# A change to a kernel

A Trainium2 kernel in raw Bass for eight cores. Each change is traced through the code before it is run; then its result is given, and at the end why.

## The inputs

The reference program's inputs, by name, type and shape, before any split over the cores:

~~~text
L0_attn_x: float32 [4, 1024, 128]
L0_attn_wq: float32 [128, 128]
L0_attn_bq: float32 [128]
L0_attn_wk: float32 [128, 128]
L0_attn_bk: float32 [128]
L0_attn_wv: float32 [128, 128]
L0_attn_bv: float32 [128]
L0_attn_wo: float32 [128, 128]
L0_attn_bo: float32 [128]
L0_ffn_W1: float32 [128, 512]
L0_ffn_b1: float32 [512]
L0_ffn_W2: float32 [512, 128]
L0_ffn_b2: float32 [128]
L1_attn_W_Q: float32 [128, 1024]
L1_attn_W_K: float32 [128, 1024]
L1_attn_W_V: float32 [128, 1024]
L1_attn_gn_weight: float32 [128]
L1_attn_gn_bias: float32 [128]
L1_ffn_cn_w1: float32 [128, 128]
L1_ffn_cn_b1: float32 [128]
L1_ffn_cn_w2: float32 [128, 64]
L1_ffn_cn_b2: float32 [64]
L1_ffn_cn_w3: float32 [64, 32]
L1_ffn_cn_b3: float32 [32]
L1_ffn_cn_w4: float32 [32, 1]
L1_ffn_cn_b4: float32 [1]
L1_ffn_gc_w1: float32 [128, 64]
L1_ffn_gc_b1: float32 [64]
L1_ffn_gc_w2: float32 [64, 32]
L1_ffn_gc_b2: float32 [32]
L1_ffn_gc_w3: float32 [32, 1]
L1_ffn_gc_b3: float32 [1]
L1_ffn_adaptive_range: float32 [1]
~~~

## The kernel

This version passes the check below. Parts that the changes do not touch are left out, as marked.

~~~python
from contextlib import ExitStack
import numpy as np
import concourse.bass as bass
from concourse import mybir
F32 = mybir.dt.float32
F32R = mybir.dt.float32r
BF16 = mybir.dt.bfloat16
ALU = mybir.AluOpType
ACT = mybir.ActivationFunctionType
AX = mybir.AxisListType
CORES = 8
BATCHES = 4
BATCH, SEQ, DIM = 1, 1024, 128
TOKENS = BATCH * SEQ
P = 128
N = 512
CPT = N // P
TILES = TOKENS // N
CHUNKS = TOKENS // P
CPB = SEQ // P
OWN = CPB // 2
EPS = 1e-5
START = 1
HEADS, HD = 16, 8
GH = 4
GROUPS = HEADS // GH
SHIFTS = 2
TERMS = 4
ROWS = 2 * TERMS * HD
PAIRS = HEADS // 2
VW = HD + 1
INTER = 512
RHEADS = 8
ROPE_DIM = 64
GAMMA = 0.96875
GN = 16
GW = DIM // GN
BASE_COUPLING = 0.1
CYCLES = 3
class Count:
    def __init__(self, base=0):
        self.base, self.n = base, 0
    def next(self):
        self.n += 1
        return self.base + self.n
def wait_apart(engine, sem, value, passed):
    engine.wait_ge(sem, value)
    engine.sem_inc(passed, 1)
def attend(nc, io, held):
    UQ = N // P
# ... lines 51 to 57 stand in the diff
    OUT_AT, FLIP_AT, SPREAD_AT = 1, 2, 4
    QUERY, KEY = 0, 1
    SIDES = ((KEY, 0), (KEY, 1), (QUERY, 1), (QUERY, 0))
    PLACED = [(i, j) for j in range(GROUPS) for i in range(3)] + [(3, j) for j in range(GROUPS)]
    FIRST = 3
    BETWEEN = [("place", 3), ("place", 4), ("place", 5), ("value", 0), ("place", 6), ("place", 7), ("place", 8), ("value", 1)]
# ... lines 64 to 76 stand in the diff
        identf, attended = held["ident"], held["attended"]
        w, bias = sb("a_w", [P, 5, P]), sb("a_bias", [P, 4])
        early = sb("b_early", [P, 12, N])
        cos, sin = (early[:, 2 * i:2 * i + 2].rearrange("p k n -> p (k n)") for i in range(2))
        xt = sb("a_xt", [P, 2, N])
        ones = sb("a_ones", [1, P])
        cos_part, sin_part = early[:, 4:6], early[:, 6:8]
        turned = early[:, 8:12]
        high, low = sb("a_high", [P, len(SIDES), N], F32R), sb("a_low", [P, len(SIDES), N], F32R)
        place = sb("a_place", [P, 2, 2, GROUPS * P], F32R)
        unit_rows, kept_rows = sb("a_unit_rows", [P, 2]), sb("a_kept_rows", [P, 2])
        q, k_ = sb("b_q", [P, PAIRS, SEQ], F32R), sb("b_k", [P, PAIRS, SEQ], F32R)
        v = sb("b_v", [P, CPB, HEADS, VW])
# ... lines 90 to 96 stand in the diff
        by_token = sb("b_by_token", [P, 2, UQ, GH])
        outs, inverses = sb("b_outs", [P, 2, N]), xt
        x_loaded = [sem(f"a_x_loaded{k}") for k in range(2)]
        angles_loaded = [sem(f"a_angles_loaded{k}") for k in range(2)]
        weights_loaded = [sem(f"a_weights_loaded{z}") for z in range(2)]
        value_weights_loaded, bias_loaded = sem("a_value_weights_loaded"), sem("a_bias_loaded")
        ident_loaded, sums_loaded = sem("a_ident_loaded"), sem("a_sums_loaded")
        cleared, place_ready, rows_ready = sem("a_cleared"), sem("a_place_ready"), sem("a_rows_ready")
        ones_set = sem("a_ones_set")
        projected, angled, turned_ready = sem("a_projected"), sem("a_angled"), sem("a_turned_ready")
        high_ready, low_ready = sem("a_high_ready"), sem("a_low_ready")
        placed, place_read = sem("a_placed"), sem("a_place_read")
        value_done, value_read = sem("a_value_done"), sem("a_value_read")
        consts_loaded = sem("b_consts_loaded")
        w_loaded, w_split = sem("b_w_loaded"), sem("b_w_split")
        shift_loaded = [sem(f"b_shift_loaded{k}") for k in range(2)]
        max_done = sem("b_max_done")
        max_read = sem("b_max_read")
        chain, shift_ready, shift_copied = sem("b_chain"), sem("b_shift_ready"), sem("b_shift_copied")
        misc_done, by_token_ready = sem("b_misc_done"), sem("b_by_token_ready")
        scored, probs_ready, probs_used = sem("b_scored"), sem("b_probs_ready"), sem("b_probs_used")
        out_cleared, out_read = sem("b_out_cleared"), sem("b_out_read")
        attended_ready, inverses_ready = sem("b_attended_ready"), sem("b_inverses_ready")
        block = ctx.enter_context(nc.Block())
        def unit_at(u):
            return u % GROUPS, 1 - u // GROUPS
        def tile_at(m):
# ... lines 124 to 131 stand in the diff
            return 2 * j + h % 2
        def moved(t):
            return 1 + max(at for at, move in enumerate(MOVES) if move[0] == t)
        misc_order = [("turn", 0), ("turn", 1)]
        for u in range(1, UNITS + 1):
            misc_order += [("flip", u - 1), ("spread", u - 1)] + [("turn", u + 1)] * (u + 1 < UNITS)
        def nth(what, u):
            return misc_order.index((what, u)) + 1
        @block.sync
        def _(sp):
            sp.dma_start(w[:, 2:4], io["w0"][:, 2:4]).then_inc(weights_loaded[KEY], 16)
            for k in range(2):
                sp.dma_start(xt[:, k], io["xT"][:, k * N:(k + 1) * N]).then_inc(x_loaded[k], 16)
            sp.dma_start(w[:, 0:2], io["w0"][:, 0:2]).then_inc(weights_loaded[QUERY], 16)
            sp.dma_start(w[:, 4], io["w0"][:, 4]).then_inc(value_weights_loaded, 16)
            sp.dma_start(bv[:], io["bv"][0:1]).then_inc(value_weights_loaded, 16)
            sp.dma_start(held["of_sum"][:], io["of_sum"]).then_inc(sums_loaded, 16)
            def move_shift(u):
                j, half = unit_at(u)
                sp.wait_ge(shift_copied, u + 1)
                for s in range(SHIFTS):
                    for h in range(2):
                        sp.dma_start(q[(1 - h) * ROWS // 2 + s::ROWS, pair_of(j, h), half * N:(half + 1) * N].bitcast(F32),
                                     shift_t[s * GH + h:(s + 1) * GH:2, u % 2]).then_inc(shift_loaded[u % 2], 16)
            move_shift(0)
            sp.dma_start(wqkv[:], io["wqkv"]).then_inc(w_loaded, 16)
            later = [name for name in held if name in io and name not in ("ident", "of_sum")]
            for name in later:
                sp.dma_start(held[name][:], io[name]).then_inc(consts_loaded, 16)
            sp.dma_start(held["residual"][:], io["x"].rearrange("(t c p) d -> p t c d", c=CPT, p=P)).then_inc(consts_loaded, 16)
            for u in range(1, UNITS):
                move_shift(u)
            sp.wait_ge(consts_loaded, (len(later) + 1) * 16)
            for k in range(2):
                sp.wait_ge(shift_loaded[k], UNITS // 2 * SHIFTS * 2 * 16)
        @block.gpsimd
        def _(pool):
            def take_low(i):
                pool.wait_ge(high_ready, i + 1)
                nc.gpsimd.tensor_tensor(low[:, i], turned[:, i], high[:, i].bitcast(F32), ALU.subtract).then_inc(low_ready, 1)
            def divide(u):
                pool.wait_ge(inverses_ready, u + 1)
                nc.gpsimd.tensor_tensor(attended[:, u], outs[:, u % 2], inverses[:, u % 2], ALU.mult).then_inc(attended_ready, 1)
            nc.gpsimd.memset(ones[:], 1.0).then_inc(ones_set, 1)
            nc.gpsimd.memset(place[:].bitcast(F32), 0.0).then_inc(cleared, 1)
            nc.gpsimd.memset(v[:], 1.0).then_inc(ones_set, 1)
            pool.wait_ge(ident_loaded, 16)
            pool.wait_ge(cleared, 1)
            by_head = identf[:].rearrange("p (d g) -> p g d", g=HEADS)
            for z, part, slot in ((KEY, 0, 0), (KEY, 0, 2), (KEY, 1, 1), (KEY, 1, 3), (QUERY, 0, 0), (QUERY, 0, 1), (QUERY, 1, 2), (QUERY, 1, 3)):
                nc.gpsimd.tensor_copy(place[:, z, part].rearrange("p (g r) -> p g r", r=32)[:, :, slot * HD:(slot + 1) * HD],
                                      by_head).then_inc(place_ready, 1)
            for i in range(len(SIDES)):
                take_low(i)
            for u in range(UNITS):
                if u > 0:
                    divide(u - 1)
                if u == 3:
                    pool.wait_ge(w_loaded, 16)
                    nc.gpsimd.tensor_copy(w_high[:], wqkv[:]).then_inc(w_split, 1)
                if u == 4:
                    pool.wait_ge(w_split, 1)
                    nc.gpsimd.tensor_tensor(w_low[:], wqkv[:], w_high[:].bitcast(F32), ALU.subtract).then_inc(w_split, 1)
            divide(UNITS - 1)
        @block.scalar
        def _(act):
            act.dma_start(bias[:], io["bias0"]).then_inc(bias_loaded, 16)
            for k in range(2):
                for t, name in ((cos, "cos0"), (sin, "sin0")):
                    act.dma_start(t[:, k * N:(k + 1) * N], io[name][:, k * N:(k + 1) * N]).then_inc(angles_loaded[k], 16)
                if k == 0:
                    act.dma_start(identf[:], io["ident"]).then_inc(ident_loaded, 16)
            def take_high(i):
                act.wait_ge(turned_ready, i + 1)
                nc.scalar.activation(high[:, i], turned[:, i], ACT.Copy).then_inc(high_ready, 1)
            def read_placed(t, side):
                i, j = PLACED[t]
                z, k = SIDES[i]
                act.wait_ge(placed, t + 1)
                if z == KEY:
                    nc.scalar.activation(k_[:, pair_of(j, side), k * N:(k + 1) * N], score_ps[:, t % BANKS], ACT.Identity,
                                         bias=unit_rows[:, 1 - side:2 - side], scale=kept_rows[:, side:side + 1]).then_inc(place_read, 1)
                else:
                    nc.scalar.activation(q[:, pair_of(j, side), k * N:(k + 1) * N], score_ps[:, t % BANKS], ACT.Copy,
                                         scale=kept_rows[:, side:side + 1]).then_inc(place_read, 1)
            def read_value(k):
                act.wait_ge(value_done, k + 1)
                if k == 0:
                    act.wait_ge(ones_set, 2)
                nc.scalar.activation(v[:, k * CPT:(k + 1) * CPT, :, 0:HD], misc_ps[:].rearrange("p (c h d) -> p c h d", c=CPT, d=HD),
                                     ACT.Copy).then_inc(value_read, 1)
            def read_out(u):
                act.wait_ge(probs_used, (u + 1) * STEPS)
                if u >= 2:
                    act.wait_ge(attended_ready, u - 1)
                nc.scalar.activation(outs[:, u % 2], out_ps[:], ACT.Copy).then_inc(out_read, 1)
            def keep_inverses(u):
                act.wait_ge(misc_done, nth("spread", u))
                if u >= 2:
                    act.wait_ge(attended_ready, u - 1)
                nc.scalar.activation(inverses[:, u % 2], misc_ps[:], ACT.Copy).then_inc(inverses_ready, 1)
            take_high(0)
            take_high(1)
            act.wait_ge(rows_ready, 2)
            read_placed(*MOVES[0])
            take_high(2)
            read_placed(*MOVES[1])
            take_high(3)
            for t, side in MOVES[2:2 * FIRST]:
                read_placed(t, side)
            for what, n in BETWEEN:
                if what == "value":
                    read_value(n)
                else:
                    for side in range(2):
                        read_placed(n, side)
            for u in range(UNITS):
                for kb in range(CPB):
                    for h in range(GH):
                        n = u * STEPS + kb * GH + h
                        act.wait_ge(scored, n + 1)
                        if n >= PROBS:
                            act.wait_ge(probs_used, n - PROBS + 1)
                        nc.scalar.activation(probs[:, n % PROBS], score_ps[:, n % BANKS], ACT.Exp,
                                             scale=float(1.0 / np.sqrt(np.float32(HD)))).then_inc(probs_ready, 1)
                        if u > 0 and (kb, h) == (OUT_AT, 1):
                            read_out(u - 1)
                        if u > 0 and (kb, h) == (SPREAD_AT + 1, 1):
                            keep_inverses(u - 1)
            read_out(UNITS - 1)
            keep_inverses(UNITS - 1)
        @block.vector
        def _(dve):
            nc.vector.memset(out_ps[:], 0.0).then_inc(out_cleared, 1)
# ... lines 266 to 272 stand in the diff
                                               in1=cos[:, at], op0=ALU.add, op1=ALU.mult)
                nc.vector.scalar_tensor_tensor(out=sin_part[:, i % 2], in0=other, scalar=bias[:, 2 * z + 1:2 * z + 2],
                                               in1=sin[:, at], op0=ALU.add, op1=ALU.mult).then_inc(angled, 1)
                dve.wait_ge(angled, i + 1)
                nc.vector.tensor_tensor(turned[:, i], cos_part[:, i % 2], sin_part[:, i % 2], ALU.add).then_inc(turned_ready, 1)
                if i == 0:
                    dve.wait_ge(ident_loaded, 16)
                    by_side = identf[:].rearrange("p (g s r) -> p s g r", g=2, s=2)
                    nc.vector.tensor_reduce(unit_rows[:], by_side[:, :, :, 0:SHIFTS], AX.XY, ALU.add).then_inc(rows_ready, 1)
# ... lines 282 to 294 stand in the diff
                if u >= 2:
                    dve.wait_ge(shift_loaded[u % 2], u // 2 * SHIFTS * 2 * 16)
                nc.vector.tensor_copy(shift_t[:, u % 2], misc_ps[0:SHIFTS * GH]).then_inc(shift_copied, 1)
            def invert(u):
                dve.wait_ge(misc_done, nth("flip", u))
                nc.vector.reciprocal(by_token[:, u % 2].rearrange("p q h -> p (q h)"), misc_ps[:, 0:UQ * GH]).then_inc(by_token_ready, 1)
# ... lines 301 to 311 stand in the diff
                    invert(ahead // STEPS - 1)
                    inverted += 1
            copy_shift(UNITS - 1)
            for u in range(inverted, UNITS):
                invert(u)
        @block.tensor
# ... lines 318 to 324 stand in the diff
                    pe.wait_ge(angled, i - 1)
                nc.tensor.matmul(plain, w[:, 2 * z], xt[:, k], start=True, stop=True)
                nc.tensor.matmul(other, w[:, 2 * z + 1], xt[:, k], start=True, stop=True).then_inc(projected, 1)
            def place_rows(t):
                i, j = PLACED[t]
                z = SIDES[i][0]
                pe.wait_ge(low_ready, i + 1)
                if t >= BANKS:
                    pe.wait_ge(place_read, moved(t - BANKS))
                for part, source in enumerate((high, low)):
                    last = nc.tensor.matmul(score_ps[:, t % BANKS], place[:, z, part, j * P:(j + 1) * P], source[:, i],
                                            start=(part == 0), stop=(part == 1))
                last.then_inc(placed, 1)
            def project_values(k):
                if k:
                    pe.wait_ge(value_read, k)
                else:
                    pe.wait_ge(value_weights_loaded, 2 * 16)
                    pe.wait_ge(ones_set, 1)
                nc.tensor.matmul(misc_ps[:], ones[:], bv[:], start=True, stop=False)
                for c in range(CPT):
                    last = nc.tensor.matmul(misc_ps[:, c * P:(c + 1) * P], xt[:, k, c * P:(c + 1) * P], w[:, 4], start=False, stop=(c == CPT - 1))
                last.then_inc(value_done, 1)
            def max_tile(m):
                u, hh, qb, keys = tile_at(m)
                j, half = unit_at(u)
                if m == 0:
                    pe.wait_ge(place_read, FIRST)
                elif m == STEPS // 2:
# ... lines 354 to 365 stand in the diff
                if nth(what, u) > 1:
                    pe.wait_ge({"turn": shift_copied, "flip": by_token_ready, "spread": inverses_ready}[before[0]], before[1] + 1)
                else:
                    pe.wait_ge(value_read, 2)
            def turn(u):
                pe.wait_ge(shift_ready, u + 1)
                misc_free("turn", u)
                for qb in range(UQ):
                    last = nc.tensor.transpose(misc_ps[0:SHIFTS * GH, qb * P:(qb + 1) * P],
                                               shift[:, u % 2, qb].rearrange("p s h -> p (s h)").bitcast(F32), identf[:])
                last.then_inc(misc_done, 1)
            def flip_sums(u):
                pe.wait_ge(out_read, u + 1)
                misc_free("flip", u)
                for qb in range(UQ):
                    last = nc.tensor.matmul(misc_ps[:, qb * GH:(qb + 1) * GH], outs[:, u % 2, qb * P:(qb + 1) * P], held["of_sum"][:],
                                            start=True, stop=True)
                last.then_inc(misc_done, 1)
            def spread_inverses(u):
                pe.wait_ge(by_token_ready, u + 1)
                for qb in range(UQ):
                    for h in range(GH):
                        last = nc.tensor.matmul(misc_ps[32 * h:32 * h + 32, qb * P:(qb + 1) * P],
                                                by_token[:, u % 2, qb, h:h + 1].broadcast_to([P, P // GH]), identf[:], start=True, stop=True)
                last.then_inc(misc_done, 1)
            def beside(m):
                if m % STEPS == TURN_AT and 0 < m // STEPS <= UNITS:
                    turn(m // STEPS - 1)
                if m < SCORES:
                    max_tile(m)
            def apply(u, kb):
                if kb == 0:
                    if u > 0:
                        pe.wait_ge(out_read, u)
                    else:
                        pe.wait_ge(out_cleared, 1)
                pe.wait_ge(probs_ready, u * STEPS + (kb + 1) * GH)
                for at, h in enumerate(SCORE_HEADS):
                    n = u * STEPS + kb * GH + at
                    nc.tensor.matmul(out_ps[32 * h:32 * h + VW], v[:, kb, unit_at(u)[0] * GH + h], probs[:, n % PROBS],
                                     start=(kb == 0), stop=(kb == CPB - 1)).then_inc(probs_used, 1)
            for i in range(len(SIDES)):
                project(i)
            pe.wait_ge(place_ready, 2 * TERMS)
            for t in range(FIRST):
                place_rows(t)
            pe.wait_ge(sums_loaded, 16)
            for m in range(LEAD):
                beside(m)
                if m % 2 and m // 2 < len(BETWEEN):
                    what, n = BETWEEN[m // 2]
                    (place_rows if what == "place" else project_values)(n)
            for u in range(UNITS):
                j, half = unit_at(u)
                pe.wait_ge(shift_loaded[u % 2], (u // 2 + 1) * SHIFTS * 2 * 16)
                for kb in range(CPB):
                    for at, h in enumerate(SCORE_HEADS):
                        n = u * STEPS + kb * GH + at
                        if n >= BANKS:
                            pe.wait_ge(probs_ready, n - BANKS + 1)
                        else:
                            pe.wait_ge(place_read, len(MOVES))
                        nc.tensor.matmul(score_ps[:, n % BANKS], k_[rows_of(h), pair_of(j, h), kb * P:(kb + 1) * P],
                                         q[rows_of(h), pair_of(j, h), half * N:(half + 1) * N], start=True, stop=True).then_inc(scored, 1)
                        beside(n + LEAD)
                    if kb > 0:
                        apply(u, kb - 1)
                    elif u > 0:
                        apply(u - 1, CPB - 1)
                    if kb == FLIP_AT and u > 0:
                        flip_sums(u - 1)
                    if kb == SPREAD_AT and u > 0:
                        spread_inverses(u - 1)
            apply(UNITS - 1, CPB - 1)
            flip_sums(UNITS - 1)
            spread_inverses(UNITS - 1)
def norm_stats(dve, y, stats, mean_var, chain, chained, done, passed):
    for c in range(CPT):
        last = dve.bn_stats(stats[:, c], y[:, c])
    last.then_inc(chain, 1)
    wait_apart(dve, chain, chained.next(), passed)
# ... lines 447 to 449 left out
def norm_apply(dve, y, out, deviation, inverse, mean_var, chain, chained, done):
    dve.reciprocal(inverse, deviation).then_inc(chain, 1)
    dve.wait_ge(chain, chained.next())
    for c in range(CPT):
        last = dve.tensor_scalar(out(c), y[:, c:c + 1], mean_var[:, c, 0:1], inverse[:, c:c + 1],
                                 ALU.subtract, ALU.mult)
    last.then_inc(done, 1)
def project_out_and_ffn(nc, held):
    FB = INTER // P
    with ExitStack() as ctx:
        def sb(name, shape, dt=F32):
            return ctx.enter_context(nc.sbuf_tensor(name, shape, dt))
        def sem(name):
            return ctx.enter_context(nc.semaphore(name))
        wo_ps, y_ps, turn1_ps, turn2_ps = (ctx.enter_context(nc.psum_tensor(f"c_{n}", [P, N], F32))
                                           for n in ("wo_ps", "y_ps", "turn1_ps", "turn2_ps"))
        h_ps = ctx.enter_context(nc.psum_tensor("c_h_ps", [P, FB, N], F32))
# ... lines 467 to 473 left out
        x1t, h = sb("c_x1t", [P, 2, N]), sb("c_h", [P, FB, N])
# ... lines 475 to 484 left out
        chain = [sem(f"c_chain{s}") for s in range(2)]
# ... lines 486 to 493 left out
        block = ctx.enter_context(nc.Block())
        def place(t):
            return TILES - 1 - t
        def tile(t):
            return slice(place(t) * N, (place(t) + 1) * N)
# ... lines 499 to 532 left out
        def _(act):
# ... lines 534 to 547 left out
            def step(t, k, first=False, last=False):
# ... lines 549 to 552 left out
                if not first:
# ... lines 554 to 558 left out
                if not first:
# ... lines 560 to 562 left out
            step(0, 0, first=True)
# ... lines 564 to 567 left out
        def _(pe):
# ... lines 569 to 582 left out
            def step(t, k, first=False, last=False):
# ... lines 584 to 598 left out
                if not first:
# ... lines 600 to 603 left out
            step(0, 0, first=True)
# ... lines 605 to 607 left out
        def _(dve):
            def start(s, t, k, nth):
# ... lines 610 to 617 left out
                norm_stats(nc.vector, y, stats[s], mean_var[s], chain[0], Count(nth), stats_ready[s], passed)
            def finish(s, t, k, nth):
# ... lines 620 to 622 left out
                norm_apply(nc.vector, (y1, y2)[s], lambda c: (x1, x2)[s][:, k, c:c + 1], deviation[s][:], inverse[s][:], mean_var[s],
                           chain[1], Count(nth), normed[s])
            def step(t, k, first=False, last=False):
                if not last:
                    start(0, t + 1, 1 - k, 1 if first else 2 * t)
                if not first:
                    start(1, t - 1, 1 - k, 2 * t if last else 2 * t + 1)
                if not last:
                    finish(0, t + 1, 1 - k, 1 if first else 2 * t)
                if not first:
# ... lines 633 to 635 left out
            step(0, 0, first=True)
# ... lines 637 to 639 left out
def retain(nc, held, r, x3, own, context):
    RW = RHEADS * DIM
    HB = N // DIM
    HALVES = RHEADS // HB
    ITEMS = ("a", "q", "k", "fq", "v", "fk", "g")
    BANKS = len(ITEMS)
    PARTS_OF_NORM = ((CPB // 2, CPB // 2), (CPB // 4, CPB // 4), (0, CPB // 4))
    with ExitStack() as ctx:
        def sb(name, shape, dt=F32):
            return ctx.enter_context(nc.sbuf_tensor(name, shape, dt))
        def sem(name):
            return ctx.enter_context(nc.semaphore(name))
        ps = ctx.enter_context(nc.psum_tensor("d_ps", [P, BANKS, HB, DIM], F32))
        out_ps = ctx.enter_context(nc.psum_tensor("d_out_ps", [P, N], F32))
# ... lines 654 to 690 left out
        chain = [sem(f"e_chain{part}") for part in range(len(PARTS_OF_NORM))]
        passed = sem("e_passed")
        block = ctx.enter_context(nc.Block())
        def bank(kind, half):
            return ps[:, (ITEMS.index(kind) * HALVES + half) % BANKS]
# ... lines 696 to 703 left out
        def _(pool):
# ... lines 705 to 721 left out
            def centre(part):
                first, count = PARTS_OF_NORM[part]
                some, its = slice(first, first + count), slice(first * GN, (first + count) * GN)
# ... lines 725 to 729 left out
                nc.gpsimd.tensor_tensor(y[:, some], centred[:, some], gw[:].unsqueeze(1).broadcast_to([P, count, DIM]),
                                        ALU.mult).then_inc(weighted_ready, 1)
# ... lines 732 to 741 left out
        def _(act):
# ... lines 743 to 757 left out
            def chunks_of(part):
                first, count = PARTS_OF_NORM[part]
                return slice(first, first + count), slice(first * GN, (first + count) * GN)
# ... lines 761 to 801 left out
        def _(dve):
            nc.vector.memset(state[:], 0.0).then_inc(state_ready, 1)
            def rope(n, c, z):
                for half in range(HALVES):
# ... lines 806 to 808 left out
                    nc.vector.tensor_tensor(by_cos[:, z, heads(half)], src, angles[0], ALU.mult)
                    nc.vector.tensor_tensor(by_sin[:, z, heads(half)], src, angles[1], ALU.mult).then_inc(roped[z], 1)
            def decay_q(n, k):
                dve.wait_ge(silu_done[0], n + 1)
                nc.vector.tensor_scalar(qd[:], qkv[:, 0, k], decay[:, 0:1], None, ALU.mult).then_inc(qd_ready, 1)
# ... lines 814 to 817 left out
            def linked(part):
                dve.wait_ge(chain[part], chained[part].next())
            def chunks_of(part):
                first, count = PARTS_OF_NORM[part]
                return range(first, first + count), slice(first, first + count), slice(first * GN, (first + count) * GN)
            def mean(part):
                its_chunks, some, its = chunks_of(part)
                dve.wait_ge(out_read, START + CPB - its_chunks[0])
                nc.vector.tensor_reduce(sums[:, its], groups(r[:, some]), AX.X, ALU.add).then_inc(chain[part], 1)
                linked(part)
                nc.vector.tensor_scalar(means[:, its], sums[:, its], 1.0 / GW, None, ALU.mult).then_inc(means_ready, 1)
            def variance(part):
                _, some, its = chunks_of(part)
                dve.wait_ge(squares_ready, part + 1)
                nc.vector.tensor_reduce(squared[:, its], groups(squares[:, some]), AX.X, ALU.add).then_inc(squared_ready, 1)
            def scale_and_add(part):
# ... lines 834 to 836 left out
                nc.vector.reciprocal(inverse[:, its], deviation[:, its]).then_inc(chain[part], 1)
                linked(part)
                dve.wait_ge(weighted_ready, part + 1)
                nc.vector.tensor_tensor(groups(y[:, some]), groups(y[:, some]),
                                        inverse[:, its].unsqueeze(2).broadcast_to([P, count * GN, GW]), ALU.mult).then_inc(chain[part], 1)
                linked(part)
                nc.vector.tensor_tensor(y[:, some], y[:, some], x2b[:, some], ALU.add).then_inc(chain[part], 1)
# ... lines 844 to 846 left out
                last.then_inc(chain[part], 1)
# ... lines 848 to 851 left out
            def apply(part):
                its_chunks, some, _ = chunks_of(part)
                dve.wait_ge(spread_ready, part + 1)
                nc.vector.reciprocal(shrink[:, some], spread[:, some]).then_inc(chain[part], 1)
                linked(part)
                for c in its_chunks:
                    last = nc.vector.tensor_scalar(x3[:, c], y[:, c], mean_var[:, c, 0:1], shrink[:, c:c + 1], ALU.subtract, ALU.mult)
                last.then_inc(x3_ready, 1)
            def pick_own(part):
# ... lines 861 to 864 left out
                nc.vector.tensor_scalar(own[:, mine], evens, pick[:, 0:1], None, ALU.mult).then_inc(chain[part], 1)
                linked(part)
                nc.vector.scalar_tensor_tensor(out=own[:, mine], in0=odds, scalar=pick[:, 1:2], in1=own[:, mine], op0=ALU.mult, op1=ALU.add)
            between = {4: ((mean, 0),), 5: ((variance, 0),), 6: ((mean, 1), (scale_and_add, 0)), 7: ((variance, 1), (apply, 0), (scale_and_add, 1))}
            for c in range(CPB):
                k, ahead = c % 2, c < CPB - 1
                for half in range(HALVES):
                    dve.wait_ge(made["a"], c * HALVES + half + 1)
                    nc.vector.tensor_tensor(am[:, heads(half)], bank("a", half), mask[:].unsqueeze(1).broadcast_to([P, HB, P]),
                                            ALU.mult).then_inc(a_masked, 1)
# ... lines 875 to 879 left out
                for half in range(HALVES if ahead else 0):
# ... lines 881 to 883 left out
                    nc.vector.scalar_tensor_tensor(out=flat, in0=flat, scalar=keep[:, c:c + 1],
                                                   in1=bank("g", half).rearrange("p h v -> p (h v)"),
                                                   op0=ALU.mult, op1=ALU.add).then_inc(state_ready, 1)
# ... lines 887 to 893 left out
        def _(pe):
            def project(n, k, kind):
                for half in range(HALVES):
# ... lines 897 to 899 left out
                    for m, (x, w) in enumerate(terms):
                        last = nc.tensor.matmul(bank(kind, half).rearrange("p h v -> p (h v)"), x[:, k],
                                                w[:, "qkv".index(kind), half * N:(half + 1) * N],
# ... lines 903 to 956 left out
            for part, (first, count) in enumerate(PARTS_OF_NORM):
                pe.wait_ge(x3_ready, part + 1)
                for c in range(first, first + count):
                    prod = nc.tensor.matmul(mean_ps, x3[:, c], token_mean[:], start=(part == 0 and c == first), stop=(first == 0 and c == count - 1))
            prod.then_inc(mean_done, 1)
def couple(nc, held, own, context, out):
    PAIR = OWN // 2
    W = PAIR * P
    LAYERS = 4
    with ExitStack() as ctx:
        def sb(name, shape, dt=F32):
            return ctx.enter_context(nc.sbuf_tensor(name, shape, dt))
        def sem(name):
            return ctx.enter_context(nc.semaphore(name))
        def psum(name, shape):
            return ctx.enter_context(nc.psum_tensor(name, shape, F32))
        uv_ps = psum("f_uv_ps", [P, 2, N])
        l1_ps = [psum(f"f_l1_ps{m}", [P, N]) for m in range(2)]
        l23_ps = [psum(f"f_l23_ps{m}", [P, N]) for m in range(2)]
        l4_ps = psum("f_l4_ps", [P, N])
# ... lines 977 to 1004 left out
        block = ctx.enter_context(nc.Block())
        pair_of = [slice(m * PAIR, (m + 1) * PAIR) for m in range(2)]
        @block.sync
        def _(sp):
            for m in range(2):
                sp.wait_ge(normed_ready, m + 1)
                sp.dma_start(out[m * PAIR:(m + 1) * PAIR].rearrange("c p d -> p c d"), normed[:, pair_of[m]]).then_inc(stored, 16)
            sp.wait_ge(stored, 2 * 16)
        @block.gpsimd
        def _(pool):
            nc.gpsimd.memset(eps[:], EPS).then_inc(eps_set, 1)
            for quarter, (source, turn) in enumerate(((2, 1.0), (3, -1.0), (0, -1.0), (1, 1.0))):
                nc.gpsimd.tensor_scalar(twisted[:, :, quarter * DIM // 4:(quarter + 1) * DIM // 4],
                                        own[:, :, source * DIM // 4:(source + 1) * DIM // 4], turn, None, ALU.mult).then_inc(twisted_ready, 1)
        @block.scalar
        def _(act):
# ... lines 1021 to 1054 left out
            for m in range(2):
                act.wait_ge(stats_ready[m], 1)
                nc.scalar.activation(deviation[:, pair_of[m]], mean_var[:, pair_of[m], 1], ACT.Sqrt, bias=eps[:, 0:1]).then_inc(deviation_ready[m], 1)
        @block.tensor
        def _(pe):
# ... lines 1060 to 1064 left out
            for m in range(2):
                pe.wait_ge(turn_read, m + 1)
                nc.tensor.matmul(l1_ps[m][:, 0:W], w1[:], xt[:, pair_of[m]].rearrange("p c t -> p (c t)"), start=True, stop=True).then_inc(layer_done[m], 1)
# ... lines 1068 to 1101 left out
        def _(dve):
            for m in range(2):
                dve.wait_ge(turned, m + 1)
                nc.vector.tensor_copy(xt[:, pair_of[m]].rearrange("p c t -> p (c t)"), l23_ps[m][:, 0:W]).then_inc(turn_read, 1)
            nc.vector.tensor_scalar(w1_turned[:], w1t[:], sign[:, 0:1], None, ALU.mult)
            nc.vector.tensor_scalar(half_b[:], cb[:, 0:2], 0.5, None, ALU.mult)
            nc.vector.tensor_scalar(ranges[:, 0:1], cb[:, 2:3], 0.3, None, ALU.mult)
            nc.vector.tensor_scalar(ranges[:, 1:2], cb[:, 2:3], 0.7, None, ALU.mult).then_inc(small_ready, 1)
# ... lines 1110 to 1114 left out
            nc.vector.tensor_scalar(base[:], tanh_g[:], ranges[:, 1:2], BASE_COUPLING, ALU.mult, ALU.add).then_inc(base_ready, 1)
            dve.wait_ge(base_ready, 1)
            def turn_on(cycle, m):
                dve.wait_ge(layer_read[m], LAYERS * (cycle + 1))
                if cycle == 0:
                    nc.vector.memset(along[:, 0, m], 1.0)
                    nc.vector.tensor_scalar(across[:, 0, m], tanh_t[:, m], ranges[:, 0:1], base[:, 0:1], ALU.mult, ALU.add).then_inc(turn_chain[m], 1)
                else:
                    nc.vector.tensor_scalar(coupling[:, m], tanh_t[:, m], ranges[:, 0:1], base[:, 0:1], ALU.mult, ALU.add).then_inc(turn_chain[m], 1)
                    dve.wait_ge(turn_chain[m], 3 * cycle - 1)
                    old_along, old_across = along[:, cycle - 1, m], across[:, cycle - 1, m]
                    nc.vector.tensor_tensor(along[:, cycle, m], old_across, coupling[:, m], ALU.mult)
                    nc.vector.tensor_tensor(across[:, cycle, m], old_along, coupling[:, m], ALU.mult).then_inc(turn_chain[m], 1)
# ... lines 1128 to 1131 left out
                if cycle < CYCLES - 1:
# ... lines 1133 to 1135 left out
                    for c in range(PAIR):
                        nc.vector.tensor_scalar(mixed[:, m, c], uv[:, 0, m * PAIR + c], along[:, cycle, m, c:c + 1], None, ALU.mult).then_inc(mix_chain[m], 1)
                    dve.wait_ge(mix_chain[m], (cycle + 1) * PAIR)
                    for c in range(PAIR):
                        last = nc.vector.scalar_tensor_tensor(out=mixed[:, m, c], in0=uv[:, 1, m * PAIR + c], scalar=across[:, cycle, m, c:c + 1],
                                                              in1=mixed[:, m, c], op0=ALU.mult, op1=ALU.add)
                    last.then_inc(mixed_ready[m], 1)
            def finish(m):
                dve.wait_ge(twisted_ready, 4)
                chained = Count()
                chain = final_chain[m]
                for c in range(m * PAIR, (m + 1) * PAIR):
                    nc.vector.tensor_scalar(y[:, c], twisted[:, c], across[:, CYCLES - 1, m, c % PAIR:c % PAIR + 1], None, ALU.mult)
                last = nc.vector.tensor_scalar(step_a[:, m], along[:, CYCLES - 1, m], 1.0, None, ALU.add)
                last.then_inc(chain, 1)
                dve.wait_ge(chain, chained.next())
                for c in range(m * PAIR, (m + 1) * PAIR):
                    last = nc.vector.scalar_tensor_tensor(out=y[:, c], in0=own[:, c], scalar=step_a[:, m, c % PAIR:c % PAIR + 1], in1=y[:, c],
                                                          op0=ALU.mult, op1=ALU.add)
                last.then_inc(chain, 1)
                dve.wait_ge(chain, chained.next())
                for c in range(m * PAIR, (m + 1) * PAIR):
                    last = nc.vector.bn_stats(stats[:, c], y[:, c])
                last.then_inc(chain, 1)
                dve.wait_ge(chain, chained.next())
# ... lines 1161 to 1163 left out
            def apply(m):
                dve.wait_ge(deviation_ready[m], 1)
                nc.vector.reciprocal(inverse[:, pair_of[m]], deviation[:, pair_of[m]]).then_inc(final_chain[m], 1)
                dve.wait_ge(final_chain[m], 4)
                for c in range(m * PAIR, (m + 1) * PAIR):
                    last = nc.vector.tensor_scalar(normed[:, c], y[:, c], mean_var[:, c, 0:1], inverse[:, c:c + 1], ALU.subtract, ALU.mult)
# ... lines 1170 to 1177 left out
def build(nc, io, out):
    with ExitStack() as ctx:
        def sb(name, shape, dt=F32):
            return ctx.enter_context(nc.sbuf_tensor(name, shape, dt))
# ... lines 1182 to 1185 left out
        held["residual"], held["attended"] = sb("held_residual", [P, 2, CPT, P]), sb("held_attended", [P, GROUPS * 2, N])
        held["stored"] = ctx.enter_context(nc.semaphore("out_stored"))
# ... lines 1188 to 1195 left out
def _layout(x, batch, half):
# ... lines 1197 to 1202 left out
    other = _np.arange(DIM).reshape(HEADS, 2, HD // 2)[:, ::-1].reshape(-1)
    wq, wk, wv = a["L0_attn_wq"], a["L0_attn_wk"], a["L0_attn_wv"]
    by_dim = _np.arange(DIM).reshape(HEADS, HD).T.reshape(-1)
    other = other[by_dim]
    arrays["w0"] = _np.stack([wq[by_dim].T, wq[other].T, wk[by_dim].T, wk[other].T, wv.T], 1)
    bq, bk = a["L0_attn_bq"], a["L0_attn_bk"]
    arrays["bias0"] = _np.stack([bq[by_dim], bq[other], bk[by_dim], bk[other]], 1)
# ... lines 1210 to 1216 left out
    by_head = a["L0_attn_wo"].T.reshape(GROUPS, GH, HD, DIM).transpose(1, 2, 0, 3)
    arrays["woT"] = _np.concatenate([by_head, _np.zeros((GH, P // GH - HD, GROUPS, DIM), f)], 1).reshape(P, GROUPS, DIM)
    arrays["of_sum"] = _np.eye(P, dtype=f)[:, HD::P // GH]
# ... lines 1220 to 1271 left out
~~~

## The check

Each version is built for the chip and then run in the instruction-level simulator with its race detector on. The run must end, and the outputs must be finite and agree with the reference within bounds. A version can fail by a data race, a semaphore race, a deadlock, NaN or inf, wrong values, a read of memory that it has not written, or a refusal by the build. The simulator fills memory that was never written with NaN and refuses most reads of bytes that still belong to an earlier tile. The race detector takes semaphore waits and drains, with what follows from them, as order. Queue order serves between TensorE's matmuls and transposes, except in the row-tile case below; on another engine it does not order a compute instruction's write after an earlier compute instruction's read, whatever the distance. It also counts as data races, when nothing orders them, two engines on one PSUM bank and 32-partition quadrant, reads included; two matmuls from different row tiles of one tiling mode into one bank and quadrant; and two Pool instructions in which different Q7 cores both read or both write the same 16 partitions, the cores being counted from each operand's start partition. A wait on an engine's compute instruction covers its earlier compute instructions. Most reads of SBUF or PSUM bytes last written under another tensor's name are refused, padding included.

## Change 1, to the kernel above

~~~diff
--- before.py
+++ after.py
@@ -51,7 +51,7 @@
     UNITS = GROUPS * SEQ // N
     STEPS = GH * CPB
     SCORES = UNITS * STEPS
-    BANKS = 3
+    BANKS, MAX_BANKS = 2, 4
     LEAD = STEPS + 12
     TURN_AT = 6
     PROBS = 12
@@ -64,13 +64,13 @@
     BETWEEN += [("place", t) for t in range(9, len(PLACED))]
     MOVES = [(t, side) for side in range(2) for t in range(FIRST)]
     MOVES += [(t, side) for t in range(FIRST, len(PLACED)) for side in range(2)]
-    SCORE_HEADS, MAX_HEADS = (0, 2, 1, 3), (2, 0, 3, 1)
+    SCORE_HEADS, MAX_HEADS = (0, 1, 2, 3), (2, 0, 3, 1)
     with ExitStack() as ctx:
         def sb(name, shape, dt=F32):
             return ctx.enter_context(nc.sbuf_tensor(name, shape, dt))
         def sem(name):
             return ctx.enter_context(nc.semaphore(name))
-        max_ps = ctx.enter_context(nc.psum_tensor("b_max_ps", [P, BANKS, N], F32))
+        max_ps = ctx.enter_context(nc.psum_tensor("b_max_ps", [P, MAX_BANKS, N], F32))
         score_ps = ctx.enter_context(nc.psum_tensor("b_score_ps", [P, BANKS, N], F32))
         out_ps = ctx.enter_context(nc.psum_tensor("b_out_ps", [P, N], F32))
         misc_ps = ctx.enter_context(nc.psum_tensor("b_misc_ps", [P, N], F32))
@@ -90,7 +90,7 @@
         wqkv = sb("b_wqkv", io["wqkv"].shape)
         w_high, w_low = held["w_high"], held["w_low"]
         probs = early[:]
-        half_max, full_max = sb("b_half_max", [P, 2, GH, UQ, 2]), sb("b_full_max", [P, GH, UQ])
+        full_max = sb("b_full_max", [P, 2, GH, UQ])
         shift = sb("b_shift", [P, 2, UQ, SHIFTS, GH], F32R)
         shift_t = sb("b_shift_t", [SHIFTS * GH, 2, N])
         bv = shift_t[0:1, 1]
@@ -124,8 +124,8 @@
             u, i = divmod(m, STEPS)
             if u == 0:
                 half, i = divmod(i, STEPS // 2)
-                return u, MAX_HEADS[2 * half + i % 2], i // 4, i // 2 % 2
-            return u, MAX_HEADS[i % GH], i // GH // 2, i // GH % 2
+                return u, MAX_HEADS[2 * half + i // 2 % 2], i // 4, i % 2
+            return u, MAX_HEADS[i // 2 % GH], i // 2 // GH, i % 2
         def rows_of(h):
             return slice(h // 2 * ROWS, h // 2 * ROWS + ROWS)
         def pair_of(j, h):
@@ -266,7 +266,7 @@
             dve.wait_ge(bias_loaded, 16)
             for i, (z, k) in enumerate(SIDES):
                 at = slice(k * N, (k + 1) * N)
-                plain, other = (max_ps[:, 0], max_ps[:, 1]) if i % 2 == 0 else (max_ps[:, 2], misc_ps[:])
+                plain, other = (max_ps[:, i % 2 * 2], max_ps[:, i % 2 * 2 + 1])
                 dve.wait_ge(angles_loaded[k], 2 * 16)
                 dve.wait_ge(projected, i + 1)
                 nc.vector.scalar_tensor_tensor(out=cos_part[:, i % 2], in0=plain, scalar=bias[:, 2 * z:2 * z + 1],
@@ -282,13 +282,10 @@
                     nc.vector.tensor_reduce(kept_rows[:], by_side, AX.XY, ALU.add).then_inc(rows_ready, 1)
             def split(u):
                 part = [shift[:, u % 2, :, s].rearrange("p q h -> p h q") for s in range(SHIFTS)]
-                halves = half_max[:, u % 2]
-                dve.wait_ge(max_read, (u + 1) * STEPS)
-                nc.vector.tensor_tensor(full_max[:], halves[:, :, :, 0], halves[:, :, :, 1], ALU.max).then_inc(chain, 1)
-                dve.wait_ge(chain, 2 * u + 1)
-                nc.vector.tensor_scalar(part[0], full_max[:], -1.0, None, ALU.mult).then_inc(chain, 1)
-                dve.wait_ge(chain, 2 * u + 2)
-                nc.vector.scalar_tensor_tensor(out=part[1], in0=full_max[:], scalar=-1.0, in1=part[0].bitcast(F32),
+                dve.wait_ge(max_read, (u + 1) * STEPS // 2)
+                nc.vector.tensor_scalar(part[0], full_max[:, u % 2], -1.0, None, ALU.mult).then_inc(chain, 1)
+                dve.wait_ge(chain, u + 1)
+                nc.vector.scalar_tensor_tensor(out=part[1], in0=full_max[:, u % 2], scalar=-1.0, in1=part[0].bitcast(F32),
                                                op0=ALU.mult, op1=ALU.subtract).then_inc(shift_ready, 1)
             def copy_shift(u):
                 dve.wait_ge(misc_done, nth("turn", u))
@@ -301,11 +298,13 @@
             inverted = 0
             for m in range(SCORES):
                 u, hh, qb, keys = tile_at(m)
-                dve.wait_ge(max_done, m + 1)
-                nc.vector.tensor_reduce(half_max[:, u % 2, hh, qb, keys:keys + 1], max_ps[:, m % BANKS], AX.X, ALU.max).then_inc(max_read, 1)
+                if keys == 1:
+                    first = (m - 1) % MAX_BANKS
+                    dve.wait_ge(max_done, m + 1)
+                    nc.vector.tensor_reduce(full_max[:, u % 2, hh, qb:qb + 1], max_ps[:, first:first + 2], AX.XY, ALU.max).then_inc(max_read, 1)
                 if m % STEPS == STEPS - 1:
                     split(u)
-                if u > 0 and m % STEPS == TURN_AT - BANKS:
+                if u > 0 and m % STEPS == TURN_AT - MAX_BANKS + 1:
                     copy_shift(u - 1)
                 ahead = m + 1 - LEAD - (FLIP_AT + 1) * GH
                 if ahead >= STEPS and ahead % STEPS == 0:
@@ -318,7 +317,7 @@
         def _(pe):
             def project(i):
                 z, k = SIDES[i]
-                plain, other = (max_ps[:, 0], max_ps[:, 1]) if i % 2 == 0 else (max_ps[:, 2], misc_ps[:])
+                plain, other = (max_ps[:, i % 2 * 2], max_ps[:, i % 2 * 2 + 1])
                 pe.wait_ge(weights_loaded[z], 16)
                 pe.wait_ge(x_loaded[k], 16)
                 if i >= 2:
@@ -354,12 +353,12 @@
                     pe.wait_ge(place_read, 2 * FIRST)
                 elif m % STEPS == 0 and u <= GROUPS:
                     pe.wait_ge(place_read, moved(FIRST * (u + 1) - 1) if u < GROUPS else len(MOVES))
-                if m >= BANKS:
-                    pe.wait_ge(max_read, m - BANKS + 1)
+                if m >= MAX_BANKS:
+                    pe.wait_ge(max_read, (m - MAX_BANKS) // 2 + 1)
                 else:
                     pe.wait_ge(angled, len(SIDES))
                 first = half * N + qb * P
-                nc.tensor.matmul(max_ps[:, m % BANKS], q[rows_of(hh), pair_of(j, hh), first:first + P],
+                nc.tensor.matmul(max_ps[:, m % MAX_BANKS], q[rows_of(hh), pair_of(j, hh), first:first + P],
                                  k_[rows_of(hh), pair_of(j, hh), keys * N:(keys + 1) * N], start=True, stop=True).then_inc(max_done, 1)
             def misc_free(what, u):
                 before = misc_order[nth(what, u) - 2]
~~~

### Trace

**Step 1. Hunks in order.**
- H1: `BANKS` goes from 3 to 2 and `MAX_BANKS = 4` is new. `FIRST`, `LEAD`, `TURN_AT` and `PROBS` keep their values.
- H2: `SCORE_HEADS` becomes (0, 1, 2, 3). `max_ps` gets 4 banks and `score_ps` gets 2.
- H3: `half_max` goes, and `full_max` becomes `[P, 2, GH, UQ]`.
- H4: `tile_at` makes the two key halves of one head and query block adjacent.
- H5 and H9: the projections use `max_ps` banks 0,1 and 2,3, with `misc_ps` no longer used there.
- H6: `split` loses one link of `chain`, and its `max_read` count is halved.
- H7: one reduction covers two banks, on odd `m` only. The `copy_shift` place is restated.
- H8: `max_tile` uses `MAX_BANKS` and the halved `max_read` count.
- Not in the diff, but reading `BANKS`: `place_rows`, `read_placed`, the score matmuls and the Exp activation.

**Step 2. PSUM space and operand rules.**
Banks are 4 + 2 + 1 + 1 = 8, as 3 + 3 + 1 + 1 was. SBUF use falls: 64 + 16 fp32 values per partition become 32.
The new reduction reads `max_ps[:, first:first + 2]`, shaped [128, 2, 512], over XY into `full_max[:, u % 2, hh, qb:qb + 1]`, shaped [128, 1]. The Trainium skill's page "Advanced Engine Details and Errata" says that one instruction may read several PSUM banks. Each matmul still writes 512 columns into one bank. Nothing here is refused.

**Step 3. Projections (H5, H9).**
i = 0 uses banks 0,1 and i = 1 uses banks 2,3. i = 2 returns to banks 0,1 and first waits on `angled` at 1, which the second vector read of i = 0 increments. i = 3 waits for 2. The first four max tiles use `pe.wait_ge(angled, len(SIDES))`, which is 4. Every reuse follows its read.

**Step 4. Does `tile_at` still cover every tile?**
For u = 0, each half has i = 0..15: head index `2 * half + i // 2 % 2`, qb = i // 4, keys = i % 2. This gives 2 heads × 4 blocks × 2 halves = 16. The first half takes heads 2 and 0, both side 0, matching the wait at `FIRST`. The second takes heads 3 and 1, side 1.
For u > 0, i = 0..31 gives heads i // 2 % 4 and qb = i // 8, with no repeats. At the last, i = 31, it gives head 1, qb 3, keys 1. Coverage is complete, so `full_max[:, u % 2]` is fully written before `split`.

**Step 5. Max-bank reuse and row tiles.**
m = 1 reduces banks 0,1, m = 3 reduces banks 2,3, and m = 255 gives first = 254 % 4 = 2. Tile 4 waits on `max_read` at 1, tile 5 at 1, and tile 6 at 2. Tile 255 waits for 251 // 2 + 1 = 126, which covers pair 250/251.
Heads from two row tiles reuse a bank only after a vector read whose own wait covered the earlier matmul, so they are ordered. `split(u)` waits for 16(u + 1) reads, the right total.

**Step 6. Does the vector queue block the max tiles?**
`copy_shift(u - 1)` comes at residue 6 - 4 + 1 = 3, an odd tile. PE transposes before tile residue 6. Tiles up to residue 5 need reads only up to residue 1, so PE reaches the transpose. Tile 6 needs the read at residue 3, which precedes `copy_shift`.
`invert(0)` comes at m = 87. PE issues tile 87 beside score 43, then reaches `flip_sums(0)` at kb = 2, and tile 87 needs reads only up to tile 83. No cycle arises here.

**Step 7. `split` and its chain.**
For u = 0, `chain` reaches 1 and the wait is `u + 1` = 1. For u = 7 both are 8. `full_max` alternates by u % 2, and unit 2's first reduction reuses slot 0. Its tiles 64 and 65 lie after unit 1 in PE order. Tile 64 + 6 follows turn(1), but the earlier pair needs its own look: does a wait cover `split(0)`'s second read? `turn(0)` waits on `shift_ready` at 1 before tile 38, and the vector's `copy_shift(0)` waits on that turn's `misc_done`. The vector reaches unit 2 only after that, so the read is ordered.

**Step 8. Score banks with the new head order.**
Score n uses bank n % 2. Heads 0 and 2 share bank 0 although they sit on row tiles 0-63 and 64-127. The page "PSUM — Partial Sum Buffer" warns that different row tiles in one bank must be synchronised. Score 2 waits on `probs_ready` at 2 - 2 + 1 = 1, and the Exp of score 0 waited on `scored` at 1, so they are ordered. `apply` uses the same `SCORE_HEADS` for its probability index, so heads and probabilities agree.

**Step 9. Placement with two banks.**
The remaining reader of `BANKS` is:
- `if t >= BANKS: pe.wait_ge(place_read, moved(t - BANKS))`

`FIRST` is still 3, and PE runs `for t in range(FIRST): place_rows(t)` before anything else follows.
`MOVES` begins (0,0), (1,0), (2,0), (0,1), (1,1), (2,1). Hence moved(0) = 1 + 3 = 4.
- t = 0: no bank wait, writes bank 0, `placed` becomes 1.
- t = 1: no bank wait, writes bank 1, `placed` becomes 2.
- t = 2: 2 >= 2, so PE waits for `place_read` at 4.

Can the scalar queue supply four reads first? Its order is `read_placed(*MOVES[0])` with `placed` at 1, `take_high(2)`, `read_placed(*MOVES[1])` with `placed` at 2, then `take_high(3)`. `place_read` is then 2. Next, `for t, side in MOVES[2:2 * FIRST]` starts with (2, 0), which runs `act.wait_ge(placed, t + 1)` with t = 2, thus 3.
`placed` reaches 3 only from PE's `place_rows(2)`. PE wants `place_read` at 4, which needs the move (0,1), queued after (2,0). Each waits for the other. No other instruction increments either semaphore.
With three banks, t = 2 skipped the wait, and t = 3 came after all the first-side moves could run.

**Step 10. Anything met before that point?**
Up to there only loads, projections, turned sums, high/low splits and two placements run. `low_ready` can reach 4, since `take_high(3)` precedes the blocked move, so PE is stopped by `place_read` alone. Steps 3 and 8 found no conflict in those accesses.

**Step 11. Weighing.**
The stall of Step 9 follows from fixed queue order and occurs on every schedule. The max path, row tiles and shapes close. The forecast is a deadlock: PE at `place_rows(2)` waits on `place_read` 4, while the scalar engine waits on `placed` 3.

Verdict before the run: it deadlocks (chance of passing: 2 in 100).

### Result

The version deadlocked.

~~~text
DeadlockException: Deadlock detected!
simulate(): machine quiescent with 41 timeline(s) still parked — deadlock:
  core 0 I-1095: parked on SemWait { wait: SyncWait { sync_type: semaphore, id: 129, ant_name: Some("b_max_done"), wait_mode: sem_ge_imm, wait_value: Some(2), wait_reg: None }, receive_overhead_ns: 7 }
  core 0 I-1449: parked on SemWait { wait: SyncWait { sync_type: semaphore, id: 121, ant_name: Some("a_place_read"), wait_mode: sem_ge_imm, wait_value: Some(4), wait_reg: None }, receive_overhead_ns: 29 }
[cut]
~~~

## Trying a fix

Step 9 found this. The wait for `a_place_read` at 4 is `place_rows(2)` on PE, from `moved(0)`; the one for `b_max_done` at 2 is the vector queue before its first max reduction, a consequence. Both sides of each placement must be read before the next placement's.

~~~diff
--- before.py
+++ after.py
@@ -63,6 +63,5 @@
     BETWEEN = [("place", 3), ("place", 4), ("place", 5), ("value", 0), ("place", 6), ("place", 7), ("place", 8), ("value", 1)]
     BETWEEN += [("place", t) for t in range(9, len(PLACED))]
-    MOVES = [(t, side) for side in range(2) for t in range(FIRST)]
-    MOVES += [(t, side) for t in range(FIRST, len(PLACED)) for side in range(2)]
+    MOVES = [(t, side) for t in range(len(PLACED)) for side in range(2)]
     SCORE_HEADS, MAX_HEADS = (0, 1, 2, 3), (2, 0, 3, 1)
     with ExitStack() as ctx:
@@ -349,5 +348,5 @@
                 j, half = unit_at(u)
                 if m == 0:
-                    pe.wait_ge(place_read, FIRST)
+                    pe.wait_ge(place_read, 2 * FIRST - 1)
                 elif m == STEPS // 2:
                     pe.wait_ge(place_read, 2 * FIRST)
~~~

`moved(0)` becomes 2, and both reads of placement 0 need only `placed` at 1, so `place_rows(2)` can go on. The first two max tiles need side 0 of placements 0 to 2; (2, 0) is now the fifth move, hence `2 * FIRST - 1`. The later counts, 6 and up, stay right. The remaining risk is a race or a stall in the parts of the change that the deadlock kept from running, though their counts recount cleanly. Chance of passing: 88 in 100.

The patched version passed the check.

The pass confirms the reordered `MOVES` with its new first count, tried only together, in the simulator; it was not run on a chip. It cures the stall and keeps two score banks. The first max tile now waits for five reads where three served. "Both sides of each placement must be read before the next placement's" is false: `place_rows(t)` needs only placement t - 2 read.

## Why change 1 failed

The deciding rule comes from the code: a bank-reuse wait on one engine is safe only if the other engine's queue can supply its count before it needs the tile held back. Here `moved(0)` counted a move queued behind (2, 0), which itself needs `place_rows(2)`.

Before the change three banks protected these lines: t = 2 skipped `if t >= BANKS`. The PSUM page adds that ScalarE's queue is strict FIFO. A chip would hang too (not run).

The trace in hindsight. Step 9 decided it, with the right cause.

Step 9's "The remaining reader of `BANKS` is" `place_rows` is false: `read_placed` also uses `score_ps[:, t % BANKS]`. Step 10's "only loads, projections, turned sums, high/low splits and two placements run" is false: Pool memsets and `place` copies, the `out_ps` memset, the row reductions and two `read_placed` moves run as well.

Step 1 swaps two hunk numbers, and Step 3's heading repeats the slip: in the diff's order the eighth hunk is `project` and the ninth is `max_tile`. Step 10's "Steps 3 and 8 found no conflict in those accesses" is also loose, because the score matmuls of Step 8 come after the stall and no step checked the bank accesses of the two placements.

The counts of Steps 2 to 8 recount correctly. The patched version's pass supports their closures in the simulator, since it keeps those lines, except the wait at `FIRST` that Step 4 cites, which the patch replaces. No second fault showed.

To carry over. When a change lowers a bank count, recompute every reuse wait from its first affected trip, and check that the consumer's queue order can supply that count before it needs the very tile being held back. When that order is then altered, recount every wait that uses a position in it.
